# Graph network: three mean-aggregation stages, then a gated edge convolution with normalisation

A Trainium2 kernel in raw Bass, and a series of changes to it. Each change is traced through the code, then its result is given.

Edges are cut into 782 tiles of 128 (`NT`) and taken in 832 steps (`NS`), each step belonging to one of 49 windows of 128 nodes. In each of three `sage_sums` and `sage_adds` passes, GpSimd gathers source rows into `msg`, the vector engine builds a one-hot matrix in `oh4` from `iota` and `dlo`, the tensor engine multiplies the two into PSUM banks 0 to 3, and the vector engine adds the result to a window of `acc`. Products with node weights follow each of the first two passes, and a convolution over edge features with batch normalisation follows the third. The tensor `ps` has eight banks of 512 fp32 columns, which the views `ps_prod`, `ps_tr`, `ps_pre`, `ps_ohT` and `ps_agg` share. Semaphores order everything by hand, several of them seeded by the sync engine with the number of free slots.

## The inputs

The reference program's inputs, by name, type and shape:

~~~text
x: float32 [6250, 128]
src: int32 [100000]
dst: int32 [100000]
edge_attr_16: float32 [100000, 16]
L0_gnn_Wl: float32 [3, 128, 128]
L0_gnn_bl: float32 [3, 128]
L0_gnn_Wr: float32 [3, 128, 128]
L1_gnn_Wf: float32 [128, 272]
L1_gnn_bf: float32 [128]
L1_gnn_Ws: float32 [128, 272]
L1_gnn_bs: float32 [128]
L1_gnn_bn_gamma: float32 [128]
L1_gnn_bn_beta: float32 [128]
L1_gnn_ln_gamma: float32 [128]
L1_gnn_ln_beta: float32 [128]
~~~

## The kernel

This version passes the check below. Parts that the changes do not touch are left out, as marked.

~~~python
import concourse.bass as bass
from concourse import mybir
from concourse.alu_op_type import AluOpType as ALU
from contextlib import ExitStack
P = 128
N = 6250
E = 100000
F = 128
ED = 16
NW = -(-N // P)
NP = NW * P
NT = -(-E // P)
EP = NT * P
G = 4
UB = 16
GB = UB // G
NS = -(-(NT + NW - 1) // UB) * UB
NG = NS // G
NC = -(-NS // P)
CW = 7
NCH = NW // CW
FA = F + 1
EA_TURNS = 46
EA_C = EP * ED // P // EA_TURNS
EA_GROUPS = [(0, 0), (0, 1), (0, 2), (1, 0), (1, 1), (1, 2), (2, 0), (2, 1)]
PAD = 1 << 20
EPS = 1e-5
assert EP * ED == P * EA_TURNS * EA_C and EA_TURNS < NS // UB
assert NW == CW * NCH and EP == P * NT
def build_gnn(nc, x, xT, src, dst, ea, eaT, w0, bl, blT, w1, we, b1, bn, out):
    f32, i32, bf16 = mybir.dt.float32, mybir.dt.int32, mybir.dt.bfloat16
    ACT = mybir.ActivationFunctionType
    X = mybir.AxisListType.X
    ctx = ExitStack()
    with ctx:
        def sb(name, shape, dt=f32):
            return ctx.enter_context(nc.sbuf_tensor(name, shape, dt))
        def sem(name):
            return ctx.enter_context(nc.semaphore(name))
        def dram(name, shape, dt=f32):
            return nc.dram_tensor(name, shape, dt).ap()
        def every_partition(row, n):
            return bass.AP(row.tensor, row.offset, [[0, P], [1, n]])
# ... lines 44 to 57 left out
        res = pq[:, r_off:2 * r_off]
        dlo = sb("dlo", [P, NC * P])
        srcs = sb("srcs", [P, NC * P], i32)
        regs = sb("regs", [1, 3 * NC * P], i32)
        xT_sb = acc[:, 0:NW * F]
        zero = sb("zero", [P, 1])
        iota = sb("iota", [P, P])
        ident = sb("ident", [P, P])
        ones = sb("ones", [P, P])
        mask = sb("mask", [P, P])
# ... lines 68 to 76 left out
        inv = sb("inv", [P, NW])
        cnt = sb("cnt", [P, NW])
        gath = sb("gath", [P, UB, 2 * F])
        msg = gath[:, :, 0:FA]
# ... lines 81 to 85 left out
        Y_STAGE, Q_STAGE = 1792, 1792
        oh4 = work[:, 3584:4096].rearrange("p (u f) -> p u f", f=P)
        tmp = work[:, 3584:4480].rearrange("p (u f) -> p u f", f=F)
        tmp2 = work[:, 4480:5376].rearrange("p (u f) -> p u f", f=F)
# ... lines 90 to 114 left out
        def part(n, dt=f32):
            v = pq[:, at[0]:at[0] + n]
            at[0] += n
            return v if dt == f32 else v.bitcast(dt)
        d_nat = part(NT + 1, i32)
        d_f = part(NT + 1)
        junk = part(NT)
        d_win = work[:, 5376:5376 + NT // 2].bitcast(bf16)
        d_rows = part(NC * P, i32)
        s_rows = part(NC * P, i32)
        d_rowsf = part(NC * P)
        s_rowsf = part(NC * P)
        assert at[0] <= r_off
        ea_part = [pq[:, 1024 + k * EA_C // 2:1024 + (k + 1) * EA_C // 2].bitcast(bf16) for k in range(3)]
        def ea_chunk(n):
            return pq[:, bass.ds(n % 2 * EA_C, EA_C)]
        NB = NW + 1
        sch = sb("sch", [P, 20, 52])
        schi = sb("schi", [P, 4, 52], i32)
        kcol = sb("kcol", [P, NC])
        tki = sb("tki", [P, NC], i32)
        tabf = sb("tabf", [P, 3, NC])
        tabi = sb("tabi", [P, 3, NC], i32)
        flag = sb("flag", [P, 1], i32)
        tri = sb("tri", [P, P])
        fd = sb("fd", [P, 1], i32)
        fs = sb("fs", [P, 1], i32)
        fe = sb("fe", [P, ED])
        fhi = sb("fhi", [P, 1], i32)
        fpos = sb("fpos", [P, 1], i32)
        fcol = sb("fcol", [P, 4])
        f_oh = sb("f_oh", [P, 52])
        f_tmp = sb("f_tmp", [P, 52])
        f_base = sb("f_base", [P, 52])
        ps = ctx.enter_context(nc.psum_tensor("ps", [P, 8, 512], f32))
        ps_prod = ps[:, 0:4, :].rearrange("p b (h f) -> p (b h) f", h=2)
        ps_tr = ps[:, 4:8, :].rearrange("p b (h f) -> p (b h) f", h=4)
        ps_pre = ps[:, 0:4, :].rearrange("p (g b) (h f) -> p g (b h) f", g=2, h=2)
        ps_ohT = ps[:, 4:6, :].rearrange("p g (t f) -> p g t f", t=G)
        ps_agg = ps[:, 6:8, :].rearrange("p g (t f) -> p g t f", t=G)
        names = """const loads dnat w0_in xT_first xT_rest y_written products dve cnt S
            tki tab tab_back idx_given idx_sorted ea_sorted rows rowsf rows_tr dlo_ready srcs_ready
            fl f_onehot f_rank f_pos f_scattered f_done
            idx_ready onehots tiles_added tiles_summed h_ready h_transposed h_copied
            prod_act prod_dve var_z rs_z coef_z x1_ready x1_tr x1_copied x1_prod p_done q_staged q_written x_kept acc_clear
            ea_in ea_1 ea_r1 ea_2 ea_r2 ea_3 ea_written ea_free we_split we_in
            qi oh1 oh_tr oh_copied pre_ready added absd expd logd diffd sigd spd msgd agg
            agg_added bn_sum bn_sq sq_ready sq_used cen_ready bv_var bv_rs
            passed y_free q_free o_free f_free h_scaled var_a rs_a coef_a normed_a a_used var_b rs_b coef_b o_ready o_written ones_col"""
        s = {n: sem("s_" + n) for n in names.split()}
        s_msg = [sem(f"s_msg{u}") for u in range(UB)]
        s_qg = [sem(f"s_qg{g}") for g in range(GB)]
        s_ea = [sem(f"s_ea{g}") for g in range(GB)]
        LOADS = 8
        FROM_ONE = ("products", "prod_act", "prod_dve", "h_copied", "x1_copied", "x1_prod", "h_transposed", "x1_tr", "x_kept", "o_ready", "ea_free", "spd", "msgd", "diffd", "y_free", "o_free", "f_free")
        block = ctx.enter_context(nc.Block())
        def alone(engine):
            engine.sem_inc(s["passed"], 1)
        PAIRS = [(0, 1), (2, 3), (4, 5), (6,)]
        QUADS = [(0, 1, 2, 3), (4, 5, 6)]
        XT_PARTS = [(0, 2), (2, NCH)]
        P_BANKS = (0, 1, 6, 7)
        def y_staged(slot, w=0, n=CW):
            return work[:, bass.ds(slot * (CW * F) + (Y_STAGE + w * F), n * F)].rearrange("p (u f) -> p u f", f=F)
        def q_staged(slot, w=0, n=CW):
            return work[:, bass.ds(slot * (CW * 2 * F) + (Q_STAGE + w * 2 * F), n * 2 * F)]\
                .rearrange("p (u f) -> p u f", f=2 * F)
        def chunk(t, it, n):
            return t[:, bass.ds(it * (CW * n), CW * n)].rearrange("p (u f) -> p u f", f=n)
        @block.sync
        def _(sp):
            for name, slots in (("tiles_summed", UB), ("tiles_added", 4), ("p_done", 4), ("q_free", 2), ("q_staged", 2), ("pre_ready", GB),
                                ("added", GB), ("oh_copied", 2), ("agg", GB), ("agg_added", 2 * G)):
                sp.sem_inc(s[name], slots)
            for name in FROM_ONE:
                sp.sem_inc(s[name], 1)
            d_flat = bass.AP(dst.tensor, dst.offset, [[NT, P], [1, NT + 1]])
            sp.dma_start(d_nat, d_flat).then_inc(s["dnat"], 16)
            sp.dma_start(w0_sb[:, :, :], w0.rearrange("l k n -> k l n")).then_inc(s["w0_in"], 16)
            for part_, (c0, c1) in zip(("xT_first", "xT_rest"), XT_PARTS):
                sp.dma_start(xT_sb[:, c0 * CW * P:c1 * CW * P], xT[:, c0 * CW * P:c1 * CW * P]).then_inc(s[part_], 16)
            d2 = dst[0:EP].rearrange("(t e) -> t e", e=P)
# ... lines 197 to 199 left out
            with sp.Fori(0, NCH) as it:
                sp.wait_ge(s["prod_act"], (it + 1) * 2 + 1)
                sp.dma_start(y_dram[bass.ds(it * (CW * P), CW * P), :].rearrange("(u p) f -> p u f", p=P),
                             y_staged(it % 2)).then_inc(s["y_written"], 16)
                sp.wait_ge(s["y_written"], (it + 1) * 16)
                sp.sem_inc(s["y_free"], 1)
            sp.wait_ge(s["tki"], 1)
# ... lines 207 to 234 left out
            with sp.Fori(0, 2) as layer:
                with sp.Fori(0, NCH) as it:
                    sp.wait_ge(s["prod_act"], ((layer + 1) * NCH + it + 1) * 2 + 1)
                    sp.wait_ge(s["prod_dve"], ((layer + 1) * NCH + it + 1) * 2 + 1)
                    sp.dma_start(y_dram[bass.ds(it * (CW * P), CW * P), :].rearrange("(u p) f -> p u f", p=P),
                                 y_staged(it % 2)).then_inc(s["y_written"], 16)
                    sp.wait_ge(s["y_written"], ((layer + 1) * NCH + it + 1) * 16)
                    sp.sem_inc(s["y_free"], 1)
            sp.wait_ge(s["we_split"], 1)
# ... lines 244 to 251 left out
            def store_parts(n):
                for part_, ready in enumerate(("ea_1", "ea_2", "ea_3")):
                    sp.wait_ge(s[ready], n + 1)
                    for k, (mine, _) in enumerate(EA_GROUPS):
                        if mine == part_:
                            sp.dma_start(parts_flat[k, :, bass.ds(n * EA_C, EA_C)], ea_part[part_])\
                                .then_inc(s["ea_written"], 16)
                sp.wait_ge(s["ea_written"], (n + 1) * (16 * len(EA_GROUPS)))
                sp.sem_inc(s["ea_free"], 1)
# ... lines 261 to 299 left out
        def _(pool):
            gp = nc.gpsimd
            gp.memset(ones[:, :], 1.0).then_inc(s["const"], 1)
            gp.memset(ident[:, :], 0.0).then_inc(s["const"], 1)
            gp.memset(tri[:, :], 1.0).then_inc(s["const"], 1)
            gp.memset(mask[:, :], 1.0).then_inc(s["const"], 1)
            gp.memset(gath[:, :, F:FA], 1.0).then_inc(s["ones_col"], 1)
            gp.iota(iota[:, :], pattern=[[1, P]], base=0, channel_multiplier=0,
                    allow_small_or_imprecise_dtypes=True).then_inc(s["const"], 1)
            gp.iota(kcol[:, :], pattern=[[P, NC]], base=0, channel_multiplier=1,
                    allow_small_or_imprecise_dtypes=True).then_inc(s["const"], 1)
            pool.wait_ge(s["const"], 6)
            gp.affine_select(out=ident[:, :], in_=ident[:, :], compare_op=ALU.not_equal, fill=1.0, base=0,
                             pattern=[[-1, P]], channel_multiplier=1).then_inc(s["const"], 1)
            gp.affine_select(out=tri[:, :], in_=tri[:, :], compare_op=ALU.is_gt, fill=0.0, base=0,
                             pattern=[[1, P]], channel_multiplier=-1).then_inc(s["const"], 1)
            gp.affine_select(out=mask[:, :], in_=mask[:, :], compare_op=ALU.is_gt, fill=0.0,
                             base=N - (NW - 1) * P, pattern=[[0, P]], channel_multiplier=-1).then_inc(s["const"], 1)
            pool.wait_ge(s["tki"], 1)
            unsorted = pool.value_load(flag[0:1, 0:1], min_val=0, max_val=P)
# ... lines 320 to 335 left out
            def sage_gathers(layer):
                pool.wait_ge(s["y_written"], (layer + 1) * (NCH * 16))
                alone(pool)
                with pool.Fori(0, NS // UB) as it:
                    for half in range(2):
                        pool.wait_ge(s["idx_ready"], layer * (2 * NS // UB) + it * 2 + half + 1)
                        alone(pool)
                        for u in range(half * UB // 2, (half + 1) * UB // 2):
                            pool.indirect_dma_start(
                                msg[:, u, 0:F], None, y_dram,
                                bass.IndirectOffsetOnAxis(ap=idx[:, u:u + 1], axis=0)).then_inc(s_msg[u], 16)
# ... lines 347 to 353 left out
            with pool.Fori(0, NG // GB) as m:
                for g in range(GB):
                    pool.wait_ge(s["qi"], m * GB + g + 1)
                    alone(pool)
                    for t in range(G):
                        pool.indirect_dma_start(
                            qg[:, g, t, :], None, q_dram,
                            bass.IndirectOffsetOnAxis(ap=idx[:, g * G + t:g * G + t + 1], axis=0))\
                            .then_inc(s_qg[g], 16)
            pool.wait_ge(s["loads"], LOADS * 16)
            pool.wait_ge(s["bv_rs"], 3)
            with pool.Fori(0, NCH) as it:
# ... lines 366 to 371 left out
                    .then_inc(s["h_scaled"], 1)
                pool.wait_ge(s["h_scaled"], it * 4 + 2)
                alone(pool)
                gp.tensor_tensor(hc, hc, xc, ALU.add).then_inc(s["h_scaled"], 1)
                pool.wait_ge(s["h_scaled"], it * 4 + 3)
                alone(pool)
                gp.tensor_tensor(xc, xc, xc, ALU.add).then_inc(s["h_scaled"], 1)
        @block.tensor
        def _(pe):
            te = nc.tensor
            pe.wait_ge(s["w0_in"], 16)
            for it in range(NCH):
                pe.wait_ge(s["xT_first" if it < XT_PARTS[0][1] else "xT_rest"], 16)
                pe.wait_ge(s["prod_act"], it * 2 + 1)
                pe.wait_ge(s["prod_dve"], it * 2 + 1)
                for b, wins in enumerate(PAIRS):
                    for u in wins:
                        w = it * CW + u
                        last = te.matmul(ps_prod[:, u, :], lhsT=xT_sb[:, w * P:(w + 1) * P], rhs=w0_sb[:, 0, :],
                                         start=True, stop=True)
                    last.then_inc(s["products"], 1)
                if it == NCH // 2:
                    pe.wait_ge(s["const"], 9)
                    pe.wait_ge(s["cnt"], 1)
                    te.matmul(ps[:, 6, 0:NB + 1], lhsT=ones[:, :], rhs=sch[:, 0, 0:NB + 1], start=True, stop=True)\
                        .then_inc(s["S"], 1)
            pe.wait_ge(s["loads"], LOADS * 16)
            pe.wait_ge(s["tki"], 1)
            unsorted = pe.value_load(flag[0:1, 0:1], min_val=0, max_val=P)
            with pe.If(unsorted > 0):
                with pe.Fori(0, NT) as t:
                    pe.wait_ge(s["f_onehot"], t + 1)
                    te.matmul(ps[:, 6, 0:NB], lhsT=tri[:, :], rhs=f_oh[:, 0:NB], start=True, stop=True)
                    te.matmul(ps[:, 7, 0:NB], lhsT=ones[:, :], rhs=f_oh[:, 0:NB], start=True, stop=True)\
                        .then_inc(s["f_rank"], 1)
            pe.wait_ge(s["rowsf"], 1)
            for c in range(2 * NC):
                rows, slot = (d_rowsf, c) if c < NC else (s_rowsf, c - NC + 8)
                last = te.transpose(ps_tr[:, slot, :], rows[:, c % NC * P:(c % NC + 1) * P], ident[:, :])
            last.then_inc(s["rows_tr"], 1)
            pe.wait_ge(s["ones_col"], 1)
            def sage_sums(layer):
                with pe.Fori(0, NS // UB) as it:
                    for u in range(UB):
                        step = layer * NS + it * UB + u
                        pe.wait_ge(s_msg[u], layer * (NS // UB * 16) + (it + 1) * 16)
                        pe.wait_ge(s["onehots"], step + 1)
                        pe.wait_ge(s["tiles_added"], step + 1)
                        te.matmul(ps[:, u % 4, 0:FA], lhsT=oh4[:, u % 4, :], rhs=msg[:, u, :],
                                  start=True, stop=True).then_inc(s["tiles_summed"], 1)
            def sage_layer(layer):
                sage_sums(layer)
                pe.wait_ge(s["tiles_added"], (layer + 1) * NS + 4)
                alone(pe)
                with pe.Fori(0, NCH) as it:
                    c = layer * NCH + it
                    for k, wins in enumerate(QUADS):
                        pe.wait_ge(s["h_ready"], c * CW + wins[-1] + 1)
                        pe.wait_ge(s["h_copied"], c * 2 + 1)
                        for u in wins:
                            last = te.transpose(ps_tr[:, u, :], hr[:, u, :], ident[:, :])
                        last.then_inc(s["h_transposed"], 1)
                    for b, wins in enumerate(PAIRS):
                        pe.wait_ge(s["h_copied"], c * 2 + b // 2 + 1 + 1)
                        pe.wait_ge(s["prod_dve"] if b % 2 else s["prod_act"], (c + NCH) * 2 + 1)
                        for u in wins:
                            last = te.matmul(ps_prod[:, u, :], lhsT=hT[:, u, :],
                                             rhs=w0_sb[:, bass.ds(layer + 1, 1), :].rearrange("p a n -> p (a n)"),
                                             start=True, stop=True)
                        last.then_inc(s["products"], 1)
            with pe.Fori(0, 2) as layer:
                sage_layer(layer)
            sage_sums(2)
            pe.wait_ge(s["tiles_added"], 3 * NS + 4)
            with pe.Fori(0, NCH) as it:
                pe.wait_ge(s["x1_ready"], it + 1)
                pe.wait_ge(s["x1_copied"], it * 2 + 1)
                for wins in QUADS:
                    for u in wins:
                        last = te.transpose(ps_tr[:, u, :], x1c[:, u, :], ident[:, :])
                    last.then_inc(s["x1_tr"], 1)
                for b, wins in enumerate(PAIRS):
# ... lines 454 to 456 left out
                    for h in range(2):
                        for u in wins:
                            last = te.matmul(ps[:, 2 + b % 2 if h else P_BANKS[b], u % 2 * 2 * F:(u % 2 + 1) * 2 * F],
                                             lhsT=hT[:, u, :],
                                             rhs=w1_sb[:, h * 2 * F:(h + 1) * 2 * F], start=True, stop=True)
                    last.then_inc(s["x1_prod"], 1)
            pe.wait_ge(s["we_in"], 16 * len(EA_GROUPS))
# ... lines 464 to 466 left out
            def load_windows(first):
                pe.reg_load(w_regs, regs[0:1, bass.ds(first + NC * P, UB)])
                return [pe.snap(r, min_val=0, max_val=(NW - 1) * 2 * F) for r in w_regs]
            def ok(g):
                return not isinstance(g, int) or 0 <= g < NG
            def conv_step(j, slot, m, wins, shift):
                g = j - 1
                if ok(g):
# ... lines 475 to 477 left out
                    for t in range(G):
                        o = ps_pre[:, (slot - 1) % 2, t, :]
                        te.matmul(o, lhsT=ohT[:, (slot - 1) % 2, t, :],
                                  rhs=pq[:, bass.ds(wins[(slot - shift) * G + t], 2 * F)],
                                  start=True, stop=False)
                        last = te.matmul(o, lhsT=ea_sb[:, (slot - 1) % GB * G + t, :], rhs=we_rows[:, :],
                                         start=False, stop=True)
                    last.then_inc(s["pre_ready"], 1)
                if ok(j):
                    pe.wait_ge(s["oh1"], j + 1)
                    pe.wait_ge(s["oh_copied"], j + 1)
                    for t in range(G):
                        last = te.transpose(ps_ohT[:, slot % 2, t, :], oh[:, slot, t, :], ident[:, :])
                    last.then_inc(s["oh_tr"], 1)
                g = j - 3
                if ok(g):
                    pe.wait_ge(s["msgd"], g + 1 + 1)
                    pe.wait_ge(s["agg_added"], g * G + G)
                    for t in range(G):
                        last = te.matmul(ps_agg[:, (slot - 3) % 2, t, :], lhsT=oh[:, (slot - 3) % GB, t, :],
                                         rhs=mm[:, (slot - 3) % 2, t, :], start=True, stop=True)
                    last.then_inc(s["agg"], 1)
            wins = load_windows(0)
# ... lines 501 to 511 left out
            for w in range(0, NW, 4):
                n = min(4, NW - w)
                last = te.matmul(ps[:, 0, 0:n * F], lhsT=ones[:, :], rhs=a3[:, w:w + n, 0:F],
                                 start=w == 0, stop=w + n == NW)
            last.then_inc(s["bn_sum"], 1)
            for i, w in enumerate(range(0, NW, 4)):
                n = min(4, NW - w)
                pe.wait_ge(s["sq_ready"], i + 1)
                te.matmul(ps[:, 1, 0:n * F], lhsT=mask[:, :] if w + n == NW else ones[:, :],
                          rhs=work[:, 5376 + i % 2 * 512:5376 + i % 2 * 512 + n * F],
                          start=w == 0, stop=w + n == NW).then_inc(s["sq_used"], 1)
        @block.scalar
        def _(act):
            sc = nc.scalar
            act.dma_start(bl2[:, :], every_partition(bl[2, :], F)).then_inc(s["loads"], 16)
            act.dma_start(b1_sb[:, :], every_partition(b1, 2 * F)).then_inc(s["loads"], 16)
            act.dma_start(bn_sb[:, :, :].rearrange("p a f -> p (a f)"), every_partition(bn, 4 * F)).then_inc(s["loads"], 16)
            act.dma_start(blT_sb[:, :], blT).then_inc(s["loads"], 16)
            act.dma_start(w1_sb[:, :], w1).then_inc(s["loads"], 16)
            act.dma_start(we_sb[:, :], we).then_inc(s["loads"], 16)
            half = NW // 2 * P
            xv = x.rearrange("(w p) f -> p w f", p=P)
            xs = x_sb[:, :].rearrange("p (w f) -> p w f", f=F)
            act.dma_start(xs[:, 0:NW // 2, :], xv[:, 0:NW // 2, :]).then_inc(s["loads"], 16)
            act.dma_start(xs[:, NW // 2:NW, :], xv[:, NW // 2:NW, :]).then_inc(s["loads"], 16)
            def first_products(it):
                act.wait_ge(s["products"], (it + 1) * 4 + 1)
                sc.copy(y_staged(it % 2), ps_prod[:, 0:CW, 0:F]).then_inc(s["prod_act"], 2)
                sc.copy(chunk(res, it, F), ps_prod[:, 0:CW, F:2 * F]).then_inc(s["prod_dve"], 2)
# ... lines 541 to 544 left out
            act.wait_ge(s["rows_tr"], 1)
            act.wait_ge(s["loads"], LOADS * 16)
            sc.copy(dlo[:, :], ps_tr[:, 0:NC, :].rearrange("p c e -> p (c e)")).then_inc(s["dlo_ready"], 1)
            act.wait_ge(s["srcs_ready"], 1)
            def ea_first_part(n):
                act.wait_ge(s["ea_in"], (n + 1) * 16)
                act.wait_ge(s["ea_free"], n + 1)
                alone(act)
                sc.copy(ea_part[0], ea_chunk(n)).then_inc(s["ea_1"], 1)
            def ea_next_part(n, k):
                act.wait_ge(s[f"ea_r{k}"], n + 1)
                alone(act)
                sc.copy(ea_part[k], ea_chunk(n)).then_inc(s[f"ea_{k + 1}"], 1)
            def sage_indices(layer, a=0, b=NS // UB, first_part=False, other_parts=False):
                with act.Fori(a, b) as it:
                    for half in range(2):
                        at_ = it * UB + half * (UB // 2)
                        act.wait_ge(s["tiles_summed"], layer * NS + at_ + UB // 2)
                        sc.copy(idx[:, half * UB // 2:(half + 1) * UB // 2], srcs[:, bass.ds(at_, UB // 2)])\
                            .then_inc(s["idx_ready"], 1)
                        if other_parts:
                            ea_next_part(it - 1, half + 1)
                    if first_part:
                        ea_first_part(it)
            with act.Fori(0, 2) as layer:
                sage_indices(layer)
                with act.Fori(0, NCH) as it:
                    c = layer * NCH + it
                    act.wait_ge(s["products"], (c + NCH) * 4 + 1)
                    for k, wins in enumerate(QUADS):
                        act.wait_ge(s["h_transposed"], c * 2 + k + 1 + 1)
# ... lines 576 to 579 left out
                    for b in (0, 2):
                        act.wait_ge(s["products"], (c + NCH) * 4 + b + 1 + 1)
                        w, n = PAIRS[b][0], len(PAIRS[b])
                        sc.copy(y_staged(it % 2, w, n), ps_prod[:, w:w + n, 0:F])
# ... lines 584 to 590 left out
            def inverse_deviation(k, n, ve_, rs_, used):
                act.wait_ge(s["var_" + k], n + 1)
                if not isinstance(n, int) or n > 0:
                    act.wait_ge(s[used[0]], n + used[1])
                sc.activation(rs_[:, :], ve_[:, :], ACT.Ln).then_inc(s["rs_" + k], 1)
                act.wait_ge(s["rs_" + k], n * 2 + 1)
                sc.activation(rs_[:, :], rs_[:, :], ACT.Exp, scale=-0.5).then_inc(s["rs_" + k], 1)
            def apply_norm(out_, in_, rs_, nm_):
                for u in range(CW):
                    last = sc.activation(out_[:, u, :], in_[:, u, :], ACT.Identity, bias=nm_[:, u:u + 1],
                                         scale=rs_[:, u:u + 1])
                return last
            def norm_x1(it):
                inverse_deviation("z", it, ve, rs, ("x1_ready", 0))
                act.wait_ge(s["coef_z"], it + 1)
                act.wait_ge(s["x_kept"], it + 1)
                act.wait_ge(s["x1_tr"], it * 2 + 1)
                apply_norm(x1c, hr, rs, nm).then_inc(s["x1_ready"], 1)
            def copy_q(it, last):
# ... lines 610 to 614 left out
                for b, wins in enumerate(PAIRS):
# ... lines 616 to 619 left out
                    sc.copy(q_staged(it % 2, wins[0], n),
                            ps[:, 2 + b % 2, 0:n * 2 * F].rearrange("p (u f) -> p u f", f=2 * F)).then_inc(s["q_staged"], 1)
            norm_x1(0)
            with act.Fori(0, NCH - 1) as it:
                copy_q(it, False)
            copy_q(NCH - 1, True)
            def ok(g):
                return not isinstance(g, int) or 0 <= g < NG
            def indices(g, slot):
                act.wait_ge(s["added"], g + 1)
                sc.copy(idx[:, slot * G:(slot + 1) * G], srcs[:, bass.ds(g * G, G)]).then_inc(s["qi"], 1)
# ... lines 631 to 696 left out
        def _(dve):
# ... lines 698 to 700 left out
            def link(ins):
                chain[0] += 1
                ins.then_inc(s["dve"], 1)
                dve.wait_ge(s["dve"], base_chain[0] + chain[0])
            def in_loop(i, per_turn, before):
                base_chain[0] = before + i * per_turn
                chain[0] = 0
            S0, S_, AF, BF, NE, NN, ONE, C50, D50, DD, IND, KR, TK, WK, W128, JK = range(16)
            def row(r, a=0, b=NB):
                return sch[:, r, a:b]
            v.memset(zero[:, :], 0.0)
            link(v.memset(sch[:, :, :], 0.0))
            dve.wait_ge(s["dnat"], 16)
            link(v.tensor_copy(d_f, d_nat))
            link(v.tensor_tensor(junk, d_f[:, 1:NT + 1], d_f[:, 0:NT], ALU.subtract))
# ... lines 716 to 719 left out
            for w in range(1, NB):
                ins = v.tensor_scalar(junk.bitcast(bf16)[:, 0:NT], d_win, float(w), None, ALU.is_lt, ALU.add,
                                      accum_out=sch[:, S0, w:w + 1])
                if w < NW:
                    link(ins)
            ins.then_inc(s["cnt"], 1)
            dve.wait_ge(s["S"], 1)
            link(v.tensor_copy(row(S_, 0, NB + 1), ps[:, 6, 0:NB + 1]))
            v.tensor_copy(flag[:, :], sch[:, S_, NB:NB + 1])
            v.tensor_copy(schi[:, 0, 0:NB], row(S_))
# ... lines 730 to 741 left out
            link(v.tensor_tensor(row(DD, 0, NW), row(D50, 1, NB), row(D50, 0, NW), ALU.subtract))
            dve.wait_ge(s["const"], 9)
            for c in range(NC):
                link(v.tensor_scalar(row(IND, 0, NW), row(C50, 1, NB), kcol[:, c:c + 1], None, ALU.is_le, ALU.add,
# ... lines 746 to 754 left out
            link(v.tensor_scalar(tabf[:, 2, :], sch[:, TK, 0:NC], float(P), None, ALU.mult))
            v.tensor_copy(tabi[:, :, :], tabf[:, :, :]).then_inc(s["tab"], 1)
            dve.wait_ge(s["tki"], 1)
            unsorted = dve.value_load(flag[0:1, 0:1], min_val=0, max_val=P)
            link(v.tensor_copy(f_base[:, 0:NB], row(S_)))
            with dve.If(unsorted > 0):
                with dve.Fori(0, NT) as t:
                    dve.wait_ge(s["fl"], (t + 1) * 48)
                    f0 = s["f_done"]
                    v.tensor_single_scalar(fhi[:, :], fd[:, :], 7, ALU.arith_shift_right).then_inc(f0, 1)
                    dve.wait_ge(f0, t * 6 + 1)
                    v.tensor_copy(fcol[:, 0:1], fhi[:, :]).then_inc(f0, 1)
                    dve.wait_ge(f0, t * 6 + 2)
                    v.tensor_scalar(fcol[:, 1:2], fcol[:, 0:1], float(NW), None, ALU.min).then_inc(f0, 1)
                    dve.wait_ge(f0, t * 6 + 3)
                    v.tensor_scalar(f_oh[:, 0:NB], iota[:, 0:NB], fcol[:, 1:2], None, ALU.is_equal)\
                        .then_inc(s["f_onehot"], 1)
                    dve.wait_ge(s["f_rank"], t + 1)
                    v.tensor_tensor(f_tmp[:, 0:NB], ps[:, 6, 0:NB], f_base[:, 0:NB], ALU.add).then_inc(f0, 1)
                    dve.wait_ge(f0, t * 6 + 4)
                    v.tensor_tensor_reduce(out=row(JK), in0=f_tmp[:, 0:NB], in1=f_oh[:, 0:NB], scale=1.0, scalar=0.0,
                                           op0=ALU.mult, op1=ALU.add, accum_out=fcol[:, 2:3]).then_inc(f0, 1)
                    v.tensor_tensor(f_base[:, 0:NB], ps[:, 7, 0:NB], f_base[:, 0:NB], ALU.add).then_inc(f0, 1)
                    dve.wait_ge(f0, t * 6 + 6)
                    v.tensor_copy(fpos[:, :], fcol[:, 2:3]).then_inc(s["f_pos"], 1)
            dve.wait_ge(s["products"], NCH * 4 + 1)
            v.memset(acc[:, :], 0.0).then_inc(s["acc_clear"], 1)
            dve.wait_ge(s["rows"], 2 * NC * 16)
            for c in range(NC):
                v.tensor_scalar(d_rowsf[:, c * P:(c + 1) * P], d_rows[:, c * P:(c + 1) * P],
                                sch[:, W128, c:c + 1], None, ALU.subtract)
            v.tensor_copy(s_rowsf, s_rows).then_inc(s["rowsf"], 1)
            dve.wait_ge(s["rows_tr"], 1)
            v.tensor_copy(srcs[:, :], ps_tr[:, 8:8 + NC, :].rearrange("p c e -> p (c e)")).then_inc(s["srcs_ready"], 1)
            dve.wait_ge(s["dlo_ready"], 1)
            dve.wait_ge(s["tab_back"], 64)
            dve.wait_ge(s["acc_clear"], 1)
            dve.wait_ge(s["loads"], LOADS * 16)
            w_regs = [dve.alloc_register(f"dve_w{u}") for u in range(UB)]
            a3 = acc[:, :].rearrange("p (w f) -> p w f", f=FA)
            def load_windows(first):
                dve.reg_load(w_regs, regs[0:1, bass.ds(first, UB)])
                return [dve.snap(r, min_val=0, max_val=(NW - 1) * FA) for r in w_regs]
            def ea_rest(n, k):
                dve.wait_ge(s[f"ea_{k}"], n + 1)
                alone(dve)
                v.tensor_tensor(ea_chunk(n), ea_chunk(n), ea_part[k - 1], ALU.subtract).then_inc(s[f"ea_r{k}"], 1)
            def sage_adds(layer, a=0, b=NS // UB, split=False):
                with dve.Fori(a, b) as it:
                    wins = load_windows(it * UB)
                    first = layer * NS + it * UB
                    def onehot(u):
                        dve.wait_ge(s["tiles_summed"], first + u + 13)
                        v.tensor_scalar(oh4[:, u % 4, :], iota[:, :], dlo[:, bass.ds(it * UB + u, 1)], None,
                                        ALU.is_equal).then_inc(s["onehots"], 1)
                    onehot(0)
                    onehot(1)
                    for u in range(UB):
                        if u + 2 < UB:
                            onehot(u + 2)
                        dve.wait_ge(s["tiles_summed"], first + u + 17)
                        dve.wait_ge(s["tiles_added"], first + u + 4)
                        a = acc[:, bass.ds(wins[u], FA)]
                        v.tensor_tensor(a, a, ps[:, u % 4, 0:FA], ALU.add).then_inc(s["tiles_added"], 1)
                        if split and u % (UB // 2) == UB // 2 - 1:
                            ea_rest(it, u // (UB // 2) + 1)
            def inverse_counts(layer):
                dve.wait_ge(s["tiles_added"], (layer + 1) * NS + 4)
                link(v.tensor_scalar(cnt[:, :], a3[:, :, F], 1.0, None, ALU.max))
                link(v.reciprocal(inv[:, :], cnt[:, :]))
                alone(dve)
            n_links = chain[0]
            with dve.Fori(0, 2) as layer:
                in_loop(layer, 2, n_links)
                sage_adds(layer)
                inverse_counts(layer)
                dve.wait_ge(s["prod_act"], (layer + 1) * (NCH * 2) + 1)
                dve.wait_ge(s["prod_dve"], (layer + 1) * (NCH * 2) + 1)
                alone(dve)
                def new_h(it):
                    c = layer * NCH + it
                    dve.wait_ge(s["h_transposed"], c * 2 + 1)
                    for u in range(CW):
                        w = it * CW + u
                        v.scalar_tensor_tensor(
                            out=hr[:, u, :], in0=acc[:, bass.ds(w * FA, F)], scalar=inv[:, bass.ds(w, 1)],
                            in1=res[:, bass.ds(w * F, F)], op0=ALU.mult, op1=ALU.add).then_inc(s["h_ready"], 1)
                    dve.wait_ge(s["h_ready"], (c + 1) * CW)
                    v.tensor_copy(acc[:, bass.ds(it * (CW * FA), CW * FA)], zero[:, :].to_broadcast([P, CW * FA]))\
                        .then_inc(s["acc_clear"], 1)
                def copy_products(it):
                    c = layer * NCH + it
                    dve.wait_ge(s["y_free"], c + NCH)
                    for b in (1, 3):
                        dve.wait_ge(s["products"], (c + NCH) * 4 + b + 1 + 1)
                        w, n = PAIRS[b][0], len(PAIRS[b])
                        v.tensor_copy(y_staged(it % 2, w, n), ps_prod[:, w:w + n, 0:F])
                        v.tensor_copy(res[:, bass.ds(it * (CW * F) + w * F, n * F)].rearrange("p (u f) -> p u f", f=F),
                                      ps_prod[:, w:w + n, F:2 * F]).then_inc(s["prod_dve"], 1)
# ... lines 854 to 869 left out
            last.then_inc(s["we_split"], 1)
            sage_adds(2, 0, EA_TURNS, split=True)
            sage_adds(2, EA_TURNS)
            inverse_counts(2)
# ... lines 874 to 876 left out
            def statistics(k, src_, st, mv_, ve_):
                for u in range(CW):
                    last = v.bn_stats(st[:, u, :], src_[:, u, :])
                link(last)
                alone(dve)
                for u in range(CW):
                    last = v.bn_aggr(mv_[:, u, :], st[:, u, :])
                link(last)
                v.tensor_scalar(ve_[:, :], mv_[:, :, 1], EPS, None, ALU.add).then_inc(s["var_" + k], 1)
            def coefficients(k, n, mv_, ve_, rs_, nm_):
                dve.wait_ge(s["var_" + k], n + 1)
                dve.wait_ge(s["rs_" + k], (n + 1) * 2)
                newton(rs_[:, :], ve_[:, :], rt[:, :])
                v.scalar_tensor_tensor(out=nm_[:, :], in0=mv_[:, :, 0], scalar=-1.0, in1=rs_[:, :], op0=ALU.mult,
                                       op1=ALU.mult).then_inc(s["coef_" + k], 1)
            def newton(y, var_, t):
                link(v.tensor_tensor(t, y, y, ALU.mult))
                link(v.tensor_tensor(t, t, var_, ALU.mult))
                link(v.tensor_scalar(t, t, -0.5, 1.5, ALU.mult, ALU.add))
                link(v.tensor_tensor(y, y, t, ALU.mult))
# ... lines 897 to 915 left out
            def add_b1(it):
                for b, wins in enumerate(PAIRS):
                    n = len(wins)
                    dve.wait_ge(s["x1_prod"], it * 4 + b + 1 + 1)
                    v.tensor_tensor(
                        pq[:, bass.ds(it * (CW * 2 * F) + wins[0] * 2 * F, n * 2 * F)].rearrange("p (u f) -> p u f", u=n),
                        ps[:, P_BANKS[b], 0:n * 2 * F].rearrange("p (u f) -> p u f", u=n),
                        b1_sb[:, :].unsqueeze(1).to_broadcast([P, n, 2 * F]), ALU.add).then_inc(s["p_done"], 1)
            dve.wait_ge(s["ea_free"], EA_TURNS + 1)
# ... lines 925 to 934 left out
            def ok(g):
                return not isinstance(g, int) or 0 <= g < NG
            def conv_step(j, slot, m, wins):
                def add_sum(t):
                    g = j - 4
                    if ok(g):
                        if t == 0:
                            dve.wait_ge(s["agg"], g + 5)
                        dve.wait_ge(s["agg_added"], g * G + t + 8)
                        a = acc[:, bass.ds(wins[slot * G + t], F)]
                        v.tensor_tensor(a, a, ps_agg[:, slot % 2, t, :], ALU.add).then_inc(s["agg_added"], 1)
# ... lines 946 to 968 left out
                if ok(j):
                    dve.wait_ge(s["agg"], j + 1)
                    v.tensor_tensor(oh[:, slot, :, :], iota[:, :].unsqueeze(1).to_broadcast([P, G, P]),
                                    dlo[:, bass.ds(j * G, G)].unsqueeze(2).to_broadcast([P, G, P]), ALU.is_equal)\
                        .then_inc(s["oh1"], 1)
                add_sum(3)
# ... lines 975 to 996 left out
            NQ = -(-NW // 4)
# ... lines 998 to 1034 left out
_INS = ["x", "xT", "src", "dst", "ea", "eaT", "w0", "bl", "blT", "w1", "we", "b1", "bn"]
def kernel(**inputs):
# ... lines 1037 to 1041 left out
    def padded(v, n, fill=0):
        return np.concatenate([v, np.full((n - v.shape[0],) + v.shape[1:], fill, v.dtype)])
# ... lines 1044 to 1059 left out
    for name in _INS:
        v = np.ascontiguousarray(arrays[name])
        ins[f"in_{name}"] = v
        args.append(nc.dram_tensor(f"in_{name}", v.shape, mybir.dt.from_np(v.dtype), kind="ExternalInput").ap())
    out = nc.dram_tensor("out", (N, F), mybir.dt.from_np(np.dtype(f)), kind="ExternalOutput").ap()
# ... lines 1065 to 1068 left out
~~~

## The check

Each version is built for the chip and then run in the instruction-level simulator with its race detector on. The run must end, and the outputs must be finite and agree with the reference within bounds. A version can fail by a data race (a PSUM bank conflict among them), a semaphore race, a deadlock, NaN or inf, wrong values, a read of memory that it has not written, or a refusal by the build. The simulator fills memory that was never written with NaN and refuses most reads of bytes that still belong to an earlier tile.

## Change 1, to the kernel above

~~~diff
--- before.py
+++ after.py
@@ -152,7 +152,8 @@
         ps_pre = ps[:, 0:4, :].rearrange("p (g b) (h f) -> p g (b h) f", g=2, h=2)
         ps_ohT = ps[:, 4:6, :].rearrange("p g (t f) -> p g t f", t=G)
         ps_agg = ps[:, 6:8, :].rearrange("p g (t f) -> p g t f", t=G)
-        names = """const loads dnat w0_in xT_first xT_rest y_written products dve cnt S
+        iota_ps = ps[:, 7, 3 * P:4 * P]
+        names = """const loads dnat w0_in xT_first xT_rest y_written products dve cnt S iota_in_ps
             tki tab tab_back idx_given idx_sorted ea_sorted rows rowsf rows_tr dlo_ready srcs_ready
             fl f_onehot f_rank f_pos f_scattered f_done
             idx_ready onehots tiles_added tiles_summed h_ready h_transposed h_copied
@@ -409,6 +410,7 @@
                 rows, slot = (d_rowsf, c) if c < NC else (s_rowsf, c - NC + 8)
                 last = te.transpose(ps_tr[:, slot, :], rows[:, c % NC * P:(c % NC + 1) * P], ident[:, :])
             last.then_inc(s["rows_tr"], 1)
+            te.matmul(iota_ps, lhsT=ident[:, :], rhs=iota[:, :], start=True, stop=True).then_inc(s["iota_in_ps"], 1)
             pe.wait_ge(s["ones_col"], 1)
             def sage_sums(layer):
                 with pe.Fori(0, NS // UB) as it:
@@ -805,7 +807,7 @@
                     first = layer * NS + it * UB
                     def onehot(u):
                         dve.wait_ge(s["tiles_summed"], first + u + 13)
-                        v.tensor_scalar(oh4[:, u % 4, :], iota[:, :], dlo[:, bass.ds(it * UB + u, 1)], None,
+                        v.tensor_scalar(oh4[:, u % 4, :], iota_ps, dlo[:, bass.ds(it * UB + u, 1)], None,
                                         ALU.is_equal).then_inc(s["onehots"], 1)
                     onehot(0)
                     onehot(1)
~~~

The change copies `iota` into `iota_ps` by a matmul with `ident` after the transposes, increments `iota_in_ps` there, and makes `onehot` read `iota_ps`. Two things are to be checked: whether a semaphore wait on the vector engine orders the first `onehot` after that matmul, and whether the matmul's write into bank 7 is safe beside the copy of `ps_tr` into `srcs`.

The new matmul carries `.then_inc(s["iota_in_ps"], 1)`, and the diff adds no `dve.wait_ge` on that new name. In the first turn `onehot(0)` to `onehot(3)` ask `tiles_summed` for 13 to 16, all met by the seed of 16. The vector engine's wait on `rows_tr` is met by the last transpose, one tensor instruction before the matmul. The increment is never waited for, which is a fault of its own.

The vector engine meets another one earlier. The copy into `srcs` reads `ps_tr[:, 8:8 + NC, :]`, slots 8 to 14, so banks 6 and 7. It waits only for `rows_tr` to reach 1. Once it does, the tensor engine goes straight on to write `iota_ps`, slot 15 of the same bank 7, on all 128 partitions, while the copy may be reading slots 12 to 14.

The columns are disjoint, but the PSUM page of the Trainium skill states that two engines on one bank and quadrant collide regardless of bytes. This copy precedes `sage_adds` in the vector program, so its race comes first and can corrupt `srcs`.

Verdict: it fails with a data race.

Result: the version failed with a data race.

~~~text
PsumBankConflict: PSUM bank conflict (core 0): DVE READ(ps) and the earlier PE WRITE(ps) both use PSUM bank 7, partitions 0-31, and nothing orders them: the earlier instruction is PE instruction #65 and engine DVE is only synchronized with PE instructions through #64. Two engines may not access one 2048-byte PSUM bank within the same 32-partition quadrant at the same time, reads included and whether or not their bytes overlap (here partitions 0-127 on PE and 0-127 on DVE): the bank is one single-ported RAM per partition and the hardware does not arbitrate. On trn2 the NEFF runs to completion and NRT reports TRAINIUM_NC_ERROR_TYPE_PSUM_COLLISION (NRT_EXEC_COMPLETED_WITH_ERR, code 1004), a colliding read can return corrupted data and a colliding Activation or DVE write is mostly dropped; measured for every pairing of a PE write, an Activation read or write and a DVE read or write in one block, clean across quadrants and across banks. Order the two with a semaphore wait, or put them on different banks. (neuron-cc's scheduler fences such pairs, in a pass concourse does not run; Tile serializes the accesses to each PSUM bank.)
[cut]
~~~

## Change 2, to the kernel above

~~~diff
--- before.py
+++ after.py
@@ -152,6 +152,7 @@
         ps_pre = ps[:, 0:4, :].rearrange("p (g b) (h f) -> p g (b h) f", g=2, h=2)
         ps_ohT = ps[:, 4:6, :].rearrange("p g (t f) -> p g t f", t=G)
         ps_agg = ps[:, 6:8, :].rearrange("p g (t f) -> p g t f", t=G)
+        iota_ps = ps[:, 7, 3 * P:4 * P]
         names = """const loads dnat w0_in xT_first xT_rest y_written products dve cnt S
             tki tab tab_back idx_given idx_sorted ea_sorted rows rowsf rows_tr dlo_ready srcs_ready
             fl f_onehot f_rank f_pos f_scattered f_done
@@ -405,6 +406,7 @@
                     te.matmul(ps[:, 7, 0:NB], lhsT=ones[:, :], rhs=f_oh[:, 0:NB], start=True, stop=True)\
                         .then_inc(s["f_rank"], 1)
             pe.wait_ge(s["rowsf"], 1)
+            te.matmul(iota_ps, lhsT=ident[:, :], rhs=iota[:, :], start=True, stop=True)
             for c in range(2 * NC):
                 rows, slot = (d_rowsf, c) if c < NC else (s_rowsf, c - NC + 8)
                 last = te.transpose(ps_tr[:, slot, :], rows[:, c % NC * P:(c % NC + 1) * P], ident[:, :])
@@ -805,7 +807,7 @@
                     first = layer * NS + it * UB
                     def onehot(u):
                         dve.wait_ge(s["tiles_summed"], first + u + 13)
-                        v.tensor_scalar(oh4[:, u % 4, :], iota[:, :], dlo[:, bass.ds(it * UB + u, 1)], None,
+                        v.tensor_scalar(oh4[:, u % 4, :], iota_ps, dlo[:, bass.ds(it * UB + u, 1)], None,
                                         ALU.is_equal).then_inc(s["onehots"], 1)
                     onehot(0)
                     onehot(1)
~~~

The change copies `iota` into `iota_ps` by a matmul with `ident` before the transposes into `ps_tr`, and makes `onehot` read `iota_ps`. Two things are to be checked: whether the vector engine's wait on `rows_tr` also covers this matmul, which increments no semaphore, and whether `iota_ps` stays untouched by the `ps_tr` transposes and later PSUM writes until the last `sage_adds` ends.

The matmul stands after `pe.wait_ge(s["rowsf"], 1)` and before fourteen transposes, the last of which increments `rows_tr`. A transpose is a matmul in transpose mode, and the TensorE page of the Trainium skill states that matmuls start and end in program order. The vector engine waits for `rows_tr` to reach 1 before its copy into `srcs`, ahead of `sage_adds`. That one increment therefore covers the matmul too. Its operands are complete because the tensor engine waited for `const` at 9, and `ident` against `iota` yields exactly 0 to 127 in each partition.

The transposes fill slots 0 to 6 and 8 to 14; `iota_ps` is slot 15. A start flag on one of them clears status bits, not data. In the passes the sums and products write banks 0 to 3 and the transposes banks 4 and 5. `P_BANKS` reaches bank 7 behind `tiles_added` at 2500, the seed of 4 plus 2496 additions. Each addition waits for its sum, and each sum for its one-hot, so all 2496 reads are over.

Verdict: it passes the check.

Result: the version passed the check.

## Change 3, on top of change 2

This one passes the check and is taken as given; later changes start from it.

~~~diff
--- before.py
+++ after.py
@@ -153,7 +153,7 @@
         ps_ohT = ps[:, 4:6, :].rearrange("p g (t f) -> p g t f", t=G)
         ps_agg = ps[:, 6:8, :].rearrange("p g (t f) -> p g t f", t=G)
         iota_ps = ps[:, 7, 3 * P:4 * P]
-        names = """const loads dnat w0_in xT_first xT_rest y_written products dve cnt S
+        names = """const loads dnat w0_in xT_first xT_rest y_written products dve cnt S iota_in_ps
             tki tab tab_back idx_given idx_sorted ea_sorted rows rowsf rows_tr dlo_ready srcs_ready
             fl f_onehot f_rank f_pos f_scattered f_done
             idx_ready onehots tiles_added tiles_summed h_ready h_transposed h_copied
~~~

## Change 4, on top of change 3

~~~diff
--- before.py
+++ after.py
@@ -411,6 +411,7 @@
                 rows, slot = (d_rowsf, c) if c < NC else (s_rowsf, c - NC + 8)
                 last = te.transpose(ps_tr[:, slot, :], rows[:, c % NC * P:(c % NC + 1) * P], ident[:, :])
             last.then_inc(s["rows_tr"], 1)
+            te.matmul(iota_ps, lhsT=ident[:, :], rhs=iota[:, :], start=True, stop=True).then_inc(s["iota_in_ps"], 1)
             pe.wait_ge(s["ones_col"], 1)
             def sage_sums(layer):
                 with pe.Fori(0, NS // UB) as it:
@@ -790,6 +791,7 @@
             v.tensor_copy(srcs[:, :], ps_tr[:, 8:8 + NC, :].rearrange("p c e -> p (c e)")).then_inc(s["srcs_ready"], 1)
             dve.wait_ge(s["dlo_ready"], 1)
             dve.wait_ge(s["tab_back"], 64)
+            dve.wait_ge(s["iota_in_ps"], 1)
             dve.wait_ge(s["acc_clear"], 1)
             dve.wait_ge(s["loads"], LOADS * 16)
             w_regs = [dve.alloc_register(f"dve_w{u}") for u in range(UB)]
~~~

The change adds a second matmul of `iota` into `iota_ps`, after the transposes, which increments `iota_in_ps`, and a vector-engine wait on it before the sums. Two things are to be checked: whether the wait on `iota_in_ps` orders every `onehot` read after both writes of `iota_ps`, and whether the second write into bank 7 is safe beside the copy of `ps_tr` into `srcs`.

`iota_in_ps` starts at 0 and gets 1 from the second matmul. `dve.wait_ge(s["iota_in_ps"], 1)` stands before `dve.wait_ge(s["acc_clear"], 1)`, ahead of every `sage_adds`. The first matmul precedes the second on the tensor engine, where matmuls complete in order, so one count covers both. Each `onehot` reads after both writes, which carry equal values.

The copy into `srcs` stands before that wait, not after it: the vector program has the copy, then the waits on `dlo_ready` and `tab_back`, then the new one. The copy's own guard is `rows_tr` at 1, given by the last transpose. It reads slots 8 to 14 of `ps_tr`, of which 12 to 14 are columns 0 to 383 of bank 7.

The tensor engine's next instruction after that transpose is the second matmul, with no wait between, writing columns 384 to 511 of bank 7 on all 128 partitions. So `rows_tr` can release the copy while this write is outstanding. By the PSUM page of the Trainium skill, bank and quadrant decide a collision, not bytes, and a colliding read mostly returns wrong data; here that is source indices.

Verdict: it fails with a data race.

Result: the version failed with a data race.

~~~text
PsumBankConflict: PSUM bank conflict (core 0): DVE READ(ps) and the earlier PE WRITE(ps) both use PSUM bank 7, partitions 0-31, and nothing orders them: the earlier instruction is PE instruction #66 and engine DVE is only synchronized with PE instructions through #65. Two engines may not access one 2048-byte PSUM bank within the same 32-partition quadrant at the same time, reads included and whether or not their bytes overlap (here partitions 0-127 on PE and 0-127 on DVE): the bank is one single-ported RAM per partition and the hardware does not arbitrate. On trn2 the NEFF runs to completion and NRT reports TRAINIUM_NC_ERROR_TYPE_PSUM_COLLISION (NRT_EXEC_COMPLETED_WITH_ERR, code 1004), a colliding read can return corrupted data and a colliding Activation or DVE write is mostly dropped; measured for every pairing of a PE write, an Activation read or write and a DVE read or write in one block, clean across quadrants and across banks. Order the two with a semaphore wait, or put them on different banks. (neuron-cc's scheduler fences such pairs, in a pass concourse does not run; Tile serializes the accesses to each PSUM bank.)
[cut]
~~~
